# A change to a kernel

A Trainium2 kernel in raw Bass. Each change is traced through the code before it is run; then its result is given, and at the end why.

## The inputs

From the reference program:

~~~python
kernel_name = 'mk_dlrm_tower_d1_rec_r8_24e716'
~~~

The reference program's inputs, by name, type and shape:

~~~text
r_dense_features: float32 [512, 128]
ids: int32 [512, 26]
tbl_0: float32 [12500, 128]
tbl_1: float32 [1250, 128]
tbl_2: float32 [1250, 128]
tbl_3: float32 [1000, 128]
tbl_4: float32 [12500, 128]
tbl_5: float32 [125000, 128]
tbl_6: float32 [1250, 128]
tbl_7: float32 [12500, 128]
tbl_8: float32 [1250, 128]
tbl_9: float32 [1000, 128]
tbl_10: float32 [1000, 128]
tbl_11: float32 [1250, 128]
tbl_12: float32 [12500, 128]
tbl_13: float32 [12500, 128]
tbl_14: float32 [1250, 128]
tbl_15: float32 [1000, 128]
tbl_16: float32 [1000, 128]
tbl_17: float32 [1000, 128]
tbl_18: float32 [1250, 128]
tbl_19: float32 [12500, 128]
tbl_20: float32 [1250, 128]
tbl_21: float32 [1000, 128]
tbl_22: float32 [12500, 128]
tbl_23: float32 [12500, 128]
tbl_24: float32 [1000, 128]
tbl_25: float32 [1000, 128]
W_top1: float32 [607, 512]
b_top1: float32 [512]
W_top2: float32 [512, 256]
b_top2: float32 [256]
W_top3: float32 [256, 1]
~~~

## The kernel

This version passes the check below.

~~~python
from contextlib import ExitStack
import concourse.bass as bass
from concourse import mybir
F32 = mybir.dt.float32
F32R = mybir.dt.float32r
I32 = mybir.dt.int32
ALU = mybir.AluOpType
ACT = mybir.ActivationFunctionType
AX = mybir.AxisListType
P = 128
SLOTS = 32
ONEHOT = [10, 11, 16, 17, 18, 4]
DOTS_FROM = 20
GROUPS = [[[(0, 4)], [(19, 4)], [(23, 4)], [(4, 4)], [(12, 4)], [(8, 2)]],
          [[(0, 4)], [(19, 4)], [(23, 4)], [(5, 3)], [(12, 4)], [(8, 2)]]]
def features(group):
    return [f + k for f, n in group for k in range(n)]
ORDER = [
    "h h g0 h g1 h g2 h g3-5",
    "u0-1 h u2-3 g0 h g1 h g2 h g3 h g4-5",
    "u0-3 g0 h x0 l0:0 l1:0 g1 l2:0 l3:0 g2 e0 g3 d0-2:2 x1 l0:1 l1:1 g4 d3-5:2 l2:1 g5 l3:1 e1",
    "u0-3 p2 d0-5:3 g0 x2 l0:2 g1 l1:2 g2 l2:2 g3 l3:2 e2 g4 g5",
    "u0-3 p3 x3 l0-3:3 e3",
]
def half_of(m):
    n0 = len(ONEHOT) - 1
    return (0, m) if m < n0 else (1, m - n0)
def plan_steps():
    steps, hots = [], 0
    for t, line in enumerate(ORDER, -1):
        for word in line.split():
            kind, what = word[0], word[1:]
            what, _, tile = what.partition(":")
            first, _, last = what.partition("-")
            for n in range(int(first or 0), int(last or first or 0) + 1):
                if kind == "h":
                    steps.append(("hot", *half_of(hots)))
                    hots += 1
                else:
                    steps.append({"g": ("group", t + 1, n), "u": ("gram", t, n),
                                  "l": ("l1", int(tile or 0), n), "e": ("end", n),
                                  "d": ("dot", int(tile or 0), n), "p": ("pairs", n), "x": ("x", n)}[kind])
    return steps
def dlrm_tower(nc, dense, ids, tables, w1, b1, w2, b2, w3, out):
    B, D = dense.shape
    NF = len(tables) + 1
    N1, N2 = w2.shape
    T = B // P
    HT = T // 2
    HB = HT * P
    NCOL = NF - 1
    NQ = (NCOL + 3) // 4
    GB = 4
    UG = 8
    UB = GB * UG
    NU = P // UB
    GC = GB * NCOL
    BK = 512
    NOHS = (len(ONEHOT) - 1, len(ONEHOT))
    R8 = 8
    RP = tables[ONEHOT[0] - 1].shape[0] // R8
    NG = len(GROUPS[0])
    NPAIR = NF * (NF - 1) // 2
    ACT_ONLY = 1
    ND = 2
    ACT_CHUNKS = (2, 4, 7)
    OHB = 16
    RAW = 2
    gathered = [f for g in GROUPS[0] for f in features(g) if f]
    assert D == P and N1 == BK and sorted(gathered + ONEHOT[:-1]) == list(range(1, NF))
    assert all(tables[f - 1].shape[0] == R8 * RP for f in ONEHOT) and w1.shape[0] == 2 * D + NPAIR
    assert {f for g in GROUPS[1] for f in features(g) if f} == set(gathered) - set(ONEHOT)
    steps = plan_steps()
    banked = [s for s in steps if s[0] in ("hot", "group", "pairs")]
    def bank_of(s):
        return banked.index(s) % 2
    def stored_by_act(s):
        return s[0] != "group" or s[1] >= 1 or s[2] not in (0, 2)
    def stored_count(s):
        return sum(stored_by_act(b) == stored_by_act(s) for b in banked[:banked.index(s) + 1])
    def pair_row(i):
        return D + i * NF - i * (i + 1) // 2
    NB = N1 // P
    KF = 4
    FOLDED_ONES = 3 * P // 4 + NF - 1 - 4 * KF
    def folds():
        for r in range(4):
            at = P // 4 * r
            k, top = KF, 4 * KF + 1
            if r == 0:
                yield k, k + 1, at + top, NF - top, KF - 1, at
                yield k + 1, k + 2, at + top + 4, NF - top - 4, KF - 2, at
            else:
                yield k, k + 2, at + top, NF - top, KF - 2, at
            if 4 * (KF + 2) + r < NCOL:
                yield k + 2, k + 3, at + top + 8, NF - top - 8, KF - 3, at
    def fold_to(i):
        for k0, k1, src, _, to, at in folds():
            if k0 <= i // 4 < k1 and src // 32 == i % 4:
                return to + i // 4 - k0, at + 32 * (i % 4) + i + 1 - src
    assert all(m <= 4 * (to + k - k0) + at // 32 + 1 for k0, k1, _, m, to, at in folds() for k in range(k0, k1))
    PACKS = len(list(folds())) + 1
    NDOT = NF - 1 - DOTS_FROM
    PARTS = []
    for first, n in ((0, NDOT // 2), (NDOT // 2, NDOT - NDOT // 2)):
        PARTS.append((first, n, sum(NDOT - i for i in range(first, first + n)), P // 4 * len(PARTS)))
    ONES_AT = PARTS[1][3] + PARTS[1][2]
    NPD = ONES_AT + 1
    assert DOTS_FROM == 4 * KF + 4 and PARTS[0][2] <= 4 * KF + 1 and NPD - PARTS[1][3] <= 4 * KF + 2
    dot_rows = gathered.index(DOTS_FROM)
    assert gathered[dot_rows:dot_rows + NDOT + 1] == list(range(DOTS_FROM, NF))
    def dot_at(i):
        first, _, _, at = PARTS[i >= PARTS[1][0]]
        return at + sum(NDOT - k for k in range(first, i))
    def dots_done(t, i, a):
        def parts(m):
            return -(-(NDOT - m) // (NDOT // 2))
        return (t - ND) * sum(map(parts, range(NDOT))) + sum(map(parts, range(i))) + a // (NDOT // 2)
    def act_stores(t, q):
        return q >= (0, 2, 2, 2)[t]
    def act_builds(h, c):
        return h == 0 and c in ACT_CHUNKS
    def chunks_built(h, n, c, on_act):
        return sum(act_builds(a, k) == on_act
                   for a in range(h + 1) for m in range(NOHS[0] if a < h else n + 1)
                   for k in range(R8 if (a, m) != (h, n) else c + 1))
    def next_hot(s):
        m = s[1] * NOHS[0] + s[2] + 1
        return half_of(m) if m < sum(NOHS) else None
    def groups_of(t):
        return GROUPS[t // HT]
    def chunk_no(h, n, c):
        return (h * NOHS[0] + n) * R8 + c
    with ExitStack() as ctx:
        def sb(name, shape, dt=F32):
            return ctx.enter_context(nc.sbuf_tensor(name, shape, dt))
        def sem(name):
            return ctx.enter_context(nc.semaphore(name))
        ids_i = sb("ids_i", [P, T, NF - 1], I32)
        ids_f = sb("ids_f", [P, T, NF - 1])
        ids_t = sb("ids_t", [NF - 1, B], F32R)
        x_rows = sb("x_rows", [P, T, D])
        rows = sb("rows", [P, 2, len(gathered), D])
        emb_t = sb("emb_t", [P, T, P, SLOTS])
        z = sb("z", [P, 2, NQ, P])
        w_pair = sb("w_pair", [P, KF + 1, N1])
        w_fold = sb("w_fold", [P, KF, N1])
        prod = sb("prod", [P, NDOT // 2, D])
        dots = sb("dots", [P, 2, NPD])
        w_x = sb("w_x", [P, N1])
        w_2 = sb("w_2", [P, N1 // P, N2])
        w_3 = sb("w_3", [P, N2])
        b_2 = sb("b_2", [1, N2])
        b_2s = sb("b_2s", [1, 2, N2], F32R)
        ones = sb("ones", [1, P])
        ones_r = sb("ones_r", [1, P], F32R)
        zeros = sb("zeros", [P, 1])
        ident = sb("ident", [P, P])
        ident_r = sb("ident_r", [NF - 1, NF - 1], F32R)
        row_i = sb("row_i", [P, R8], I32)
        row_no = sb("row_no", [P, R8])
        neg_row = sb("neg_row", [P, R8])
        tab = sb("tab", [P, RAW, R8, D])
        tab_hi = sb("tab_hi", [P, NOHS[1], R8, D], F32R)
        tab_lo = sb("tab_lo", [P, NOHS[1], R8, D], F32R)
        hot = sb("hot", [P, OHB, HB], F32R)
        away = sb("away", [P, 2, HB])
        h1_t = sb("h1_t", [P, 2, NB, P])
        w_xb = h1_t[:, 1].rearrange("p c b -> p (c b)")
        h2w = sb("h2w", [P, N2])
        y = sb("y", [P, T])
        ps = ctx.enter_context(nc.psum_tensor("ps", [P, 8, BK], F32))
        ROT, GRAM, H = 0, 2, 6
        IDV, IDA = (2, 6), 4
        ids_in = sem("ids_in")
        x_in = sem("x_in")
        tab_in = [sem(f"tab_in{n}") for n in range(NOHS[1])]
        w_pair_in = sem("w_pair_in")
        w_fold_in = sem("w_fold_in")
        folded = [sem(f"folded{t}") for t in range(ND)]
        w_x_in = sem("w_x_in")
        w_2_in = sem("w_2_in")
        small_in = sem("small_in")
        rows_in = [[sem(f"rows_in{t}_{g}") for g in range(NG)] for t in range(T)]
        y_out = sem("y_out")
        zeros_ready = sem("zeros_ready")
        w_pair_zeroed = sem("w_pair_zeroed")
        ident_zeroed = sem("ident_zeroed")
        ident_ready = sem("ident_ready")
        row_i_ready = sem("row_i_ready")
        row_no_ready = sem("row_no_ready")
        pads_ready = sem("pads_ready")
        ids_f_ready = sem("ids_f_ready")
        ids_t_ps = sem("ids_t_ps")
        ids_t_ready = sem("ids_t_ready")
        w_x_ready = sem("w_x_ready")
        b_2_hi_ready = sem("b_2_hi_ready")
        b_2_ready = sem("b_2_ready")
        ids_bc_dve = sem("ids_bc_dve")
        ids_bc_act = sem("ids_bc_act")
        hi_ready = sem("hi_ready")
        lo_ready = sem("lo_ready")
        hot_dve = sem("hot_dve")
        away_ready = sem("away_ready")
        hot_act = sem("hot_act")
        hot_used = sem("hot_used")
        group_ps = sem("group_ps")
        stored_dve = sem("stored_dve")
        stored_act = sem("stored_act")
        gram_ps = sem("gram_ps")
        z_dve = sem("z_dve")
        z_act = sem("z_act")
        prod_ready = sem("prod_ready")
        dots_ready = sem("dots_ready")
        dots_ps = sem("dots_ps")
        l1_ps = sem("l1_ps")
        h1_ready = sem("h1_ready")
        l2_ps = sem("l2_ps")
        y_ready = sem("y_ready")
        def wait_stored(eng, s):
            eng.wait_ge(stored_act if stored_by_act(s) else stored_dve, stored_count(s))
        def wait_z(eng, units):
            eng.wait_ge(z_act, units)
            if units > ACT_ONLY * NU:
                eng.wait_ge(z_dve, units - ACT_ONLY * NU)
        def wait_z_free(eng, t):
            eng.wait_ge(l1_ps, (t - 1) * NB)
        def z_copies(t, u):
            bank = GRAM + 2 * (u % 2)
            for q in range(GB):
                for r in range(4):
                    cols = NCOL if t < ND else DOTS_FROM
                    nq = len(range(r, cols, 4))
                    src = ps[32 * q:32 * q + SLOTS, bank:bank + 2, 0:4 * GC].rearrange(
                        "p k (g c) -> p k g c", g=4)[:, :, :, q * NCOL + r:q * NCOL + cols:4]
                    dst = z[32 * r:32 * r + SLOTS, t % 2, 0:nq, u * UB:(u + 1) * UB].rearrange(
                        "p n (k g b) -> p k g b n", k=2, b=GB)[:, :, :, q, :]
                    yield q, src, dst
        def block_ps(c):
            return ps[:, H + c % 2, c // 2 * P:(c // 2 + 1) * P]
        def group_copies(s):
            _, t, g = s
            m = 0
            for f0, n in groups_of(t)[g]:
                yield (emb_t[:, t, :, f0:f0 + n],
                       ps[:, ROT + bank_of(s), m * P:(m + n) * P].rearrange("p (f b) -> p b f", f=n))
                m += n
        block = ctx.enter_context(nc.Block())
        @block.sync
        def _(sp):
            sp.dma_start(ids_i[:], ids.rearrange("(t p) f -> p t f", p=P)).then_inc(ids_in, 16)
            def load_table(n):
                if n >= RAW:
                    sp.wait_ge(lo_ready, n - RAW + 1)
                f = ONEHOT[n]
                sp.dma_start(tab[0:RP, n % RAW], tables[f - 1].rearrange("(p c) d -> p c d", c=R8)).then_inc(tab_in[n], 16)
            for n in range(NOHS[0]):
                load_table(n)
            sp.dma_start(w_x[:], w1[0:D, :]).then_inc(w_x_in, 16)
            sp.dma_start(w_xb, w1[D + NPAIR:, :]).then_inc(w_x_in, 16)
            sp.dma_start(w_2[:], w2.rearrange("(c p) n -> p c n", p=P)).then_inc(w_2_in, 16)
            sp.dma_start(b_2[:], b2.rearrange("(a n) -> a n", a=1)).then_inc(small_in, 16)
            sp.dma_start(w_3[:], w3.rearrange("n a -> a n").to_broadcast([P, N2])).then_inc(small_in, 16)
            sp.wait_ge(w_pair_zeroed, 1)
            for i in range(DOTS_FROM):
                at = 32 * (i % 4)
                sp.dma_start(w_pair[at + i + 1:at + NF, i // 4, :],
                             w1[pair_row(i):pair_row(i) + NF - 1 - i, :]).then_inc(w_pair_in, 16)
            for first, _, n, at in PARTS:
                w0 = pair_row(DOTS_FROM + first)
                sp.dma_start(w_pair[at:at + n, KF, :], w1[w0:w0 + n, :]).then_inc(w_pair_in, 16)
            sp.dma_start(w_pair[ONES_AT:NPD, KF, :], b1.rearrange("(a n) -> a n", a=1)).then_inc(w_pair_in, 16)
            load_table(NOHS[0])
            sp.wait_ge(w_pair_in, 16 * (DOTS_FROM + 3))
            sp.dma_start(w_fold[:], w_pair[:, 0:KF, :]).then_inc(w_fold_in, 16)
            sp.wait_ge(w_fold_in, 16)
            for i in range(4 * KF, NCOL):
                k, at = fold_to(i)
                sp.dma_start(w_fold[at:at + NF - 1 - i, k, :],
                             w1[pair_row(i):pair_row(i) + NF - 1 - i, :]).then_inc(w_fold_in, 16)
            sp.dma_start(w_fold[FOLDED_ONES:FOLDED_ONES + 1, KF - 1, :], b1.rearrange("(a n) -> a n", a=1)).then_inc(w_fold_in, 16)
            for t in range(ND):
                wait_z(sp, (t + 1) * NU)
                for k0, k1, src, m, to, at in folds():
                    sp.dma_start(z[at:at + m, t % 2, to:to + k1 - k0, :],
                                 z[src:src + m, t % 2, k0:k1, :]).then_inc(folded[t], 16)
                at = 32 * (NCOL % 4)
                sp.dma_start(z[FOLDED_ONES:FOLDED_ONES + 1, t % 2, KF - 1, :],
                             z[at:at + 1, t % 2, NQ - 1, :]).then_inc(folded[t], 16)
            for t in range(T):
                sp.wait_ge(y_ready, t + 1)
                sp.dma_start(out[t * P:(t + 1) * P, :], y[:, t:t + 1]).then_inc(y_out, 16)
            sp.wait_ge(y_out, 16 * T)
        @block.gpsimd
        def _(pool):
            nc.gpsimd.memset(ident[:], 0.0).then_inc(ident_zeroed, 1)
            nc.gpsimd.iota(row_i[:], pattern=[[1, R8]], base=0, channel_multiplier=R8).then_inc(row_i_ready, 1)
            pool.wait_ge(ident_zeroed, 1)
            nc.gpsimd.affine_select(out=ident[:], in_=ident[:], compare_op=ALU.not_equal, fill=1.0, base=0,
                                    pattern=[[-1, P]], channel_multiplier=1).then_inc(ident_ready, 1)
            pool.wait_ge(ids_in, 16)
            for t in range(T):
                if t >= 2:
                    pool.wait_ge(group_ps, (t - 1) * NG)
                for g, group in enumerate(groups_of(t)):
                    for f in features(group):
                        if f:
                            pool.indirect_dma_start(
                                out=rows[:, t % 2, gathered.index(f), :], out_offset=None, in_=tables[f - 1],
                                in_offset=bass.IndirectOffsetOnAxis(ids_i[:, t, f - 1:f], 0),
                            ).then_inc(rows_in[t][g], 16)
        @block.scalar
        def _(act):
            act.dma_start(x_rows[:], dense.rearrange("(t p) d -> p t d", p=P)).then_inc(x_in, 16)
            act.wait_ge(zeros_ready, 1)
            nc.scalar.copy(w_pair[:].rearrange("p k n -> p (k n)"),
                           zeros[:].to_broadcast([P, (KF + 1) * N1])).then_inc(w_pair_zeroed, 1)
            def split_hi(n):
                act.wait_ge(tab_in[n], 16)
                nc.scalar.copy(tab_hi[0:RP, n], tab[0:RP, n % RAW]).then_inc(hi_ready, 1)
            def build_hots(h, n):
                act.wait_ge(ids_bc_act, n + 1)
                def one_hot(c):
                    a = chunks_built(h, n, c, True)
                    act.wait_ge(away_ready, a)
                    k = chunk_no(h, n, c)
                    if k >= OHB:
                        act.wait_ge(hot_used, k - OHB + 1)
                    nc.scalar.activation(hot[0:RP, k % OHB], away[0:RP, a % 2], ACT.Relu, bias=1.0,
                                         scale=-1.0).then_inc(hot_act, 1)
                for m, c in enumerate(ACT_CHUNKS):
                    a = chunks_built(h, n, c, True)
                    if a == 1:
                        act.wait_ge(row_no_ready, 1)
                    if a > 2:
                        act.wait_ge(hot_act, a - 2)
                    nc.scalar.activation(away[0:RP, a % 2], ps[0:RP, IDA + n % 2, 0:HB], ACT.Abs,
                                         bias=neg_row[0:RP, c:c + 1]).then_inc(away_ready, 1)
                    if m:
                        one_hot(ACT_CHUNKS[m - 1])
                one_hot(ACT_CHUNKS[-1])
            def store_hot(s):
                _, h, n = s
                act.wait_ge(hot_used, chunk_no(h, n, R8 - 1) + 1)
                nc.scalar.copy(emb_t[:, h * HT:(h + 1) * HT, :, ONEHOT[n]],
                               ps[:, ROT + bank_of(s), 0:HB].rearrange("p (t b) -> p t b", t=HT)).then_inc(stored_act, 1)
            split_hi(0)
            build_hots(0, 0)
            split_hi(1)
            for s in steps:
                if s[0] == "hot":
                    ahead = next_hot(s)
                    if ahead and ahead[0] == 0:
                        build_hots(*ahead)
                        if ahead[1] + 1 < NOHS[0]:
                            split_hi(ahead[1] + 1)
                    if s == ("hot", 1, 2):
                        split_hi(NOHS[0])
                    store_hot(s)
                if s[0] == "group" and stored_by_act(s):
                    act.wait_ge(group_ps, s[1] * NG + s[2] + 1)
                    copies = list(group_copies(s))
                    for dst, src in copies[:-1]:
                        nc.scalar.copy(dst, src)
                    nc.scalar.copy(*copies[-1]).then_inc(stored_act, 1)
                elif s[0] == "gram":
                    _, t, u = s
                    act.wait_ge(gram_ps, t * NU + u + 1)
                    if u == 0 and t >= 2:
                        wait_z_free(act, t)
                    last = None
                    for q, src, dst in z_copies(t, u):
                        if act_stores(t, q):
                            last = nc.scalar.copy(dst, src)
                    last.then_inc(z_act, 1)
                elif s[0] == "pairs":
                    t = s[1]
                    act.wait_ge(dots_ps, t - ND + 1)
                    wait_z(act, (t + 1) * NU)
                    for _, _, n, at in PARTS:
                        n += at + n == ONES_AT
                        last = nc.scalar.copy(z[at:at + n, t % 2, KF, :], ps[at:at + n, ROT + bank_of(s), 0:P])
                    last.then_inc(stored_act, 1)
                elif s[0] == "l1":
                    _, t, c = s
                    if c == 0 and t >= 2:
                        act.wait_ge(l2_ps, t - 1)
                    act.wait_ge(l1_ps, t * NB + c + 1)
                    nc.scalar.activation(h1_t[:, t % 2, c], block_ps(c), ACT.Relu).then_inc(h1_ready, 1)
        @block.vector
        def _(dve):
            nc.vector.memset(zeros[:], 0.0).then_inc(zeros_ready, 1)
            nc.vector.memset(ones[:], 1.0)
            nc.vector.memset(emb_t[:, 0:HT, :, NF:], 0.0)
            dve.wait_ge(ids_in, 16)
            nc.vector.tensor_copy(ids_f[:], ids_i[:]).then_inc(ids_f_ready, 1)
            dve.wait_ge(ident_ready, 1)
            nc.vector.tensor_copy(ident_r[:], ident[0:NF - 1, 0:NF - 1])
            dve.wait_ge(row_i_ready, 1)
            nc.vector.tensor_scalar(neg_row[:], row_i[:], -1.0, None, ALU.mult)
            nc.vector.tensor_copy(row_no[:], row_i[:]).then_inc(row_no_ready, 1)
            dve.wait_ge(ids_t_ps, 1)
            nc.vector.tensor_copy(ids_t[:], ps[0:NF - 1, IDV[1], :]).then_inc(ids_t_ready, 1)
            dve.wait_ge(row_no_ready, 1)
            def split_lo(n):
                dve.wait_ge(hi_ready, n + 1)
                nc.vector.tensor_tensor(tab_lo[0:RP, n], tab[0:RP, n % RAW], tab_hi[0:RP, n].bitcast(F32),
                                        ALU.subtract).then_inc(lo_ready, 1)
            def build_hots(h, n):
                dve.wait_ge(ids_bc_dve, h * NOHS[0] + n + 1)
                for c in range(R8):
                    if h == 0 and c == 3:
                        split_lo(n)
                    if not act_builds(h, c):
                        k = chunk_no(h, n, c)
                        if k >= OHB:
                            dve.wait_ge(hot_used, k - OHB + 1)
                        nc.vector.tensor_scalar(hot[0:RP, k % OHB], ps[0:RP, IDV[h] + n % 2, 0:HB], row_no[0:RP, c:c + 1],
                                                None, ALU.is_equal).then_inc(hot_dve, 1)
            build_hots(0, 0)
            nc.vector.memset(emb_t[:, HT:, :, NF:], 0.0)
            nc.vector.memset(dots[:, :, PARTS[0][2]:PARTS[1][3]], 0.0)
            nc.vector.memset(dots[:, :, ONES_AT:], 1.0)
            at = 32 * (NCOL % 4)
            nc.vector.memset(z[at:at + 1, :, NQ - 1, :], 1.0).then_inc(pads_ready, 1)
            for s in steps:
                if s[0] == "hot":
                    if s == ("hot", 1, 3):
                        split_lo(NOHS[0])
                    if next_hot(s):
                        build_hots(*next_hot(s))
                elif s[0] == "group" and not stored_by_act(s):
                    dve.wait_ge(group_ps, s[1] * NG + s[2] + 1)
                    copies = list(group_copies(s))
                    for dst, src in copies[:-1]:
                        nc.vector.tensor_copy(dst, src)
                    nc.vector.tensor_copy(*copies[-1]).then_inc(stored_dve, 1)
                elif s[0] == "gram":
                    _, t, u = s
                    if (t, u) == (0, 0):
                        dve.wait_ge(w_x_in, 32)
                        nc.vector.tensor_tensor(w_x[:], w_x[:], w_xb, ALU.add).then_inc(w_x_ready, 1)
                        dve.wait_ge(small_in, 32)
                        nc.vector.tensor_copy(ones_r[:], ones[:])
                        nc.vector.tensor_copy(b_2s[:, 0], b_2[:]).then_inc(b_2_hi_ready, 1)
                        dve.wait_ge(b_2_hi_ready, 1)
                        nc.vector.tensor_tensor(b_2s[:, 1], b_2[:], b_2s[:, 0].bitcast(F32),
                                                ALU.subtract).then_inc(b_2_ready, 1)
                    if t < ACT_ONLY:
                        continue
                    dve.wait_ge(gram_ps, t * NU + u + 1)
                    if u == 0 and t >= 2:
                        wait_z_free(dve, t)
                    mine = [(dst, src) for q, src, dst in z_copies(t, u) if not act_stores(t, q)]
                    for dst, src in mine[:-1]:
                        nc.vector.tensor_copy(dst, src)
                    nc.vector.tensor_copy(*mine[-1]).then_inc(z_dve, 1)
                elif s[0] == "dot":
                    _, t, i = s
                    if i == 0:
                        for g, group in enumerate(groups_of(t)):
                            if max(features(group)) >= DOTS_FROM:
                                dve.wait_ge(rows_in[t][g], 16 * len(features(group)))
                    left = rows[:, t % 2, dot_rows + i:dot_rows + i + 1, :]
                    for a in range(0, NDOT - i, NDOT // 2):
                        n = min(NDOT // 2, NDOT - i - a)
                        if dots_done(t, i, a):
                            dve.wait_ge(dots_ready, dots_done(t, i, a))
                        right = dot_rows + i + 1 + a
                        nc.vector.tensor_tensor(prod[:, 0:n], left.to_broadcast([P, n, D]), rows[:, t % 2, right:right + n, :],
                                                ALU.mult).then_inc(prod_ready, 1)
                        dve.wait_ge(prod_ready, dots_done(t, i, a) + 1)
                        at = dot_at(i) + a
                        nc.vector.tensor_reduce(out=dots[:, t % 2, at:at + n], in_=prod[:, 0:n],
                                                axis=AX.X, op=ALU.add).then_inc(dots_ready, 1)
                elif s[0] == "end":
                    t = s[1]
                    dve.wait_ge(l2_ps, t + 1)
                    if t >= 1:
                        dve.wait_ge(y_ready, t)
                    nc.vector.scalar_tensor_tensor(out=h2w[:], in0=ps[:, H, BK - N2:], scalar=0.0, in1=w_3[:],
                                                   op0=ALU.max, op1=ALU.mult,
                                                   accum_out=y[:, t:t + 1]).then_inc(y_ready, 1)
        @block.tensor
        def _(pe):
            pe.wait_ge(ids_f_ready, 1)
            pe.wait_ge(ident_ready, 1)
            for t in range(T):
                last = nc.tensor.transpose(ps[0:NF - 1, IDV[1], t * P:(t + 1) * P], ids_f[:, t], ident[:])
            last.then_inc(ids_t_ps, 1)
            def broadcast_ids(h, n):
                f = ONEHOT[n] - 1
                picks = ident_r[:, f:f + 1].to_broadcast([NF - 1, P])
                if n >= 2:
                    pe.wait_ge(hot_dve, chunks_built(h, n - 2, R8 - 1, False))
                    if h == 0:
                        pe.wait_ge(hot_act, chunks_built(0, n - 2, R8 - 1, True))
                cols = ids_t[:, h * HB:(h + 1) * HB]
                nc.tensor.matmul(ps[:, IDV[h] + n % 2, 0:HB], picks, cols, start=True, stop=True).then_inc(ids_bc_dve, 1)
                if h == 0:
                    nc.tensor.matmul(ps[:, IDA + n % 2, 0:HB], picks, cols, start=True, stop=True).then_inc(ids_bc_act, 1)
            def wait_bank(s):
                k = banked.index(s)
                if k >= 2:
                    wait_stored(pe, banked[k - 2])
            def x_part(t, c):
                if t * NB + c >= 2:
                    pe.wait_ge(h1_ready, t * NB + c - 1)
                nc.tensor.matmul(block_ps(c), w_x[:, c * P:(c + 1) * P], emb_t[:, t, :, 0], start=True, stop=False)
            pe.wait_ge(ids_t_ready, 1)
            broadcast_ids(0, 0)
            broadcast_ids(0, 1)
            for s in steps:
                if s[0] == "hot":
                    _, h, n = s
                    wait_bank(s)
                    if h == 0 or n == NOHS[0]:
                        pe.wait_ge(hi_ready, n + 1)
                    bank = ps[:, ROT + bank_of(s), 0:HB]
                    for c in range(R8):
                        on_act = act_builds(h, c)
                        pe.wait_ge(hot_act if on_act else hot_dve, chunks_built(h, n, c, on_act))
                        one_hot = hot[0:RP, chunk_no(h, n, c) % OHB]
                        nc.tensor.matmul(bank, tab_hi[0:RP, n, c], one_hot, start=c == 0, stop=False)
                        if (h == 0 or n == NOHS[0]) and c == 0:
                            pe.wait_ge(lo_ready, n + 1)
                        nc.tensor.matmul(bank, tab_lo[0:RP, n, c], one_hot,
                                         start=False, stop=c == R8 - 1).then_inc(hot_used, 1)
                    m = h * NOHS[0] + n + 2
                    if m < sum(NOHS):
                        broadcast_ids(*half_of(m))
                elif s[0] == "group":
                    _, t, g = s
                    feats = features(groups_of(t)[g])
                    if 0 in feats:
                        pe.wait_ge(x_in, 16)
                    pe.wait_ge(rows_in[t][g], 16 * (len(feats) - (0 in feats)))
                    wait_bank(s)
                    for m, f in enumerate(feats):
                        src = rows[:, t % 2, gathered.index(f), :] if f else x_rows[:, t]
                        last = nc.tensor.transpose(ps[:, ROT + bank_of(s), m * P:(m + 1) * P], src, ident[:])
                    last.then_inc(group_ps, 1)
                elif s[0] == "gram":
                    _, t, u = s
                    if u == 0:
                        if t == 0:
                            pe.wait_ge(pads_ready, 1)
                        for b in [("group", t, g) for g in range(NG)] + [("hot", t // HT, NOHS[t // HT] - 1)]:
                            wait_stored(pe, b)
                        if t == 0:
                            pe.wait_ge(hot_dve, chunks_built(0, NOHS[0] - 1, R8 - 1, False))
                            pe.wait_ge(hot_act, chunks_built(0, NOHS[0] - 1, R8 - 1, True))
                    k = t * NU + u
                    if k >= 2:
                        wait_z(pe, k - 1)
                    for g in range(UG):
                        b0 = u * UB + g * GB
                        last = nc.tensor.matmul(ps[:, GRAM + 2 * (u % 2) + g // 4, g % 4 * GC:(g % 4 + 1) * GC],
                                                emb_t[:, t, b0:b0 + GB, :].rearrange("p b f -> p (b f)"),
                                                emb_t[:, t, b0:b0 + GB, 0:NCOL], start=True, stop=True)
                    last.then_inc(gram_ps, 1)
                elif s[0] == "pairs":
                    t = s[1]
                    pe.wait_ge(dots_ready, dots_done(t + 1, 0, 0))
                    wait_bank(s)
                    nc.tensor.transpose(ps[0:NPD, ROT + bank_of(s), 0:P], dots[:, t % 2], ident[:]).then_inc(dots_ps, 1)
                elif s[0] == "x":
                    t = s[1]
                    if t == 0:
                        pe.wait_ge(hot_dve, chunks_built(1, NOHS[1] - 1, R8 - 1, False))
                        pe.wait_ge(w_x_ready, 1)
                        pe.wait_ge(w_fold_in, 16 * (NCOL - 4 * KF + 2))
                    if t == ND:
                        pe.wait_ge(w_pair_in, 16 * (DOTS_FROM + 3))
                    x_part(t, 1)
                    if t >= 1:
                        pe.wait_ge(y_ready, t)
                    x_part(t, 0)
                elif s[0] == "l1":
                    _, t, c = s
                    cols = slice(c * P, (c + 1) * P)
                    if c >= 2:
                        x_part(t, c)
                    elif c == 0 and t < ND:
                        pe.wait_ge(folded[t], 16 * PACKS)
                    elif c == 0:
                        wait_z(pe, (t + 1) * NU)
                    weights, nk = (w_fold, KF) if t < ND else (w_pair, KF + 1)
                    for k in range(nk):
                        if (c, k) == (0, KF):
                            wait_stored(pe, ("pairs", t))
                        last = nc.tensor.matmul(block_ps(c), weights[:, k, cols], z[:, t % 2, k, :],
                                                start=False, stop=k == nk - 1)
                    last.then_inc(l1_ps, 1)
                elif s[0] == "end":
                    t = s[1]
                    if t == 0:
                        pe.wait_ge(w_2_in, 16)
                        pe.wait_ge(b_2_ready, 1)
                    sums = ps[:, H, BK - N2:]
                    pe.wait_ge(h1_ready, t * NB + NB - 1)
                    nc.tensor.matmul(sums, ones_r[:], b_2s[:, 0], start=True, stop=False)
                    nc.tensor.matmul(sums, ones_r[:], b_2s[:, 1], start=False, stop=False)
                    for c in range(NB):
                        pe.wait_ge(h1_ready, t * NB + c + 1)
                        last = nc.tensor.matmul(sums, h1_t[:, t % 2, c], w_2[:, c], start=False, stop=c == NB - 1)
                    last.then_inc(l2_ps, 1)
def kernel(**inputs):
    import numpy as _np
    import concourse.bacc as _bacc
    from concourse import mybir as _mybir
    from concourse.bass_utils import run_bass_kernel_spmd as _run
    nc = _bacc.Bacc("TRN2", target_bir_lowering=False, num_devices=1)
    arrays, aps = {}, {}
    tables = [f"tbl_{n}" for n in range(26)]
    for name in ["r_dense_features", "ids", *tables, "W_top1", "b_top1", "W_top2", "b_top2", "W_top3"]:
        a = _np.ascontiguousarray(inputs[name])
        arrays[f"in_{name}_dram"] = a
        aps[name] = nc.dram_tensor(f"in_{name}_dram", a.shape, _mybir.dt.from_np(a.dtype), kind="ExternalInput").ap()
    out = nc.dram_tensor("out_dram", (inputs["r_dense_features"].shape[0], 1), F32, kind="ExternalOutput").ap()
    dlrm_tower(nc, aps["r_dense_features"], aps["ids"], [aps[n] for n in tables], aps["W_top1"], aps["b_top1"],
               aps["W_top2"], aps["b_top2"], aps["W_top3"], out)
    r = _run(nc, [arrays], core_ids=[0])
    return r.results[0]["out_dram"]
~~~

## The check

Each version is built for the chip and then run in the instruction-level simulator with its race detector on. The run must end, and the outputs must be finite and agree with the reference within bounds. A version can fail by a data race, a semaphore race, a deadlock, NaN or inf, wrong values, a read of memory that it has not written, or a refusal by the build. The simulator fills memory that was never written with NaN and refuses most reads of bytes that still belong to an earlier tile.

## Change 1, to the kernel above

~~~diff
--- before.py
+++ after.py
@@ -18,9 +18,9 @@
 ORDER = [
     "h h g0 h g1 h g2 h g3-5",
     "u0-1 h u2-3 g0 h g1 h g2 h g3 h g4-5",
-    "u0-3 g0 h x0 l0:0 l1:0 g1 l2:0 l3:0 g2 e0 g3 d0-2:2 x1 l0:1 l1:1 g4 d3-5:2 l2:1 g5 l3:1 e1",
-    "u0-3 p2 d0-5:3 g0 x2 l0:2 g1 l1:2 g2 l2:2 g3 l3:2 e2 g4 g5",
-    "u0-3 p3 x3 l0-3:3 e3",
+    "u0-3 g0 h x0 l0:0 l1:0 g1 l2:0 l3:0 g2 e0 g3 d0-2:2 y0 x1 l0:1 l1:1 g4 d3-5:2 l2:1 g5 l3:1 e1",
+    "u0-3 y1 p2 d0-5:3 g0 x2 l0:2 g1 l1:2 g2 l2:2 g3 l3:2 e2 g4 y2 g5",
+    "u0-3 p3 x3 l0-3:3 e3 y3",
 ]
 def half_of(m):
     n0 = len(ONEHOT) - 1
@@ -38,7 +38,7 @@
                     hots += 1
                 else:
                     steps.append({"g": ("group", t + 1, n), "u": ("gram", t, n),
-                                  "l": ("l1", int(tile or 0), n), "e": ("end", n),
+                                  "l": ("l1", int(tile or 0), n), "e": ("end", n), "y": ("y", n),
                                   "d": ("dot", int(tile or 0), n), "p": ("pairs", n), "x": ("x", n)}[kind])
     return steps
 def dlrm_tower(nc, dense, ids, tables, w1, b1, w2, b2, w3, out):
@@ -81,6 +81,7 @@
     def pair_row(i):
         return D + i * NF - i * (i + 1) // 2
     NB = N1 // P
+    SPREAD = tables[ONEHOT[0] - 1].shape[0] // R8 // 16 * 16
     KF = 4
     FOLDED_ONES = 3 * P // 4 + NF - 1 - 4 * KF
     def folds():
@@ -149,11 +150,8 @@
         dots = sb("dots", [P, 2, NPD])
         w_x = sb("w_x", [P, N1])
         w_2 = sb("w_2", [P, N1 // P, N2])
-        w_3 = sb("w_3", [P, N2])
-        b_2 = sb("b_2", [1, N2])
-        b_2s = sb("b_2s", [1, 2, N2], F32R)
-        ones = sb("ones", [1, P])
-        ones_r = sb("ones_r", [1, P], F32R)
+        w_3 = sb("w_3", [P, N2 // P])
+        b_2 = sb("b_2", [P, N2 // P])
         zeros = sb("zeros", [P, 1])
         ident = sb("ident", [P, P])
         ident_r = sb("ident_r", [NF - 1, NF - 1], F32R)
@@ -167,8 +165,8 @@
         away = sb("away", [P, 2, HB])
         h1_t = sb("h1_t", [P, 2, NB, P])
         w_xb = h1_t[:, 1].rearrange("p c b -> p (c b)")
-        h2w = sb("h2w", [P, N2])
-        y = sb("y", [P, T])
+        h2_t = sb("h2_t", [P, N2 // P, P])
+        y = sb("y", [1, P, T])
         ps = ctx.enter_context(nc.psum_tensor("ps", [P, 8, BK], F32))
         ROT, GRAM, H = 0, 2, 6
         IDV, IDA = (2, 6), 4
@@ -194,8 +192,6 @@
         ids_t_ps = sem("ids_t_ps")
         ids_t_ready = sem("ids_t_ready")
         w_x_ready = sem("w_x_ready")
-        b_2_hi_ready = sem("b_2_hi_ready")
-        b_2_ready = sem("b_2_ready")
         ids_bc_dve = sem("ids_bc_dve")
         ids_bc_act = sem("ids_bc_act")
         hi_ready = sem("hi_ready")
@@ -216,6 +212,9 @@
         l1_ps = sem("l1_ps")
         h1_ready = sem("h1_ready")
         l2_ps = sem("l2_ps")
+        h2_act = sem("h2_act")
+        h2_dve = sem("h2_dve")
+        y_ps = sem("y_ps")
         y_ready = sem("y_ready")
         def wait_stored(eng, s):
             eng.wait_ge(stored_act if stored_by_act(s) else stored_dve, stored_count(s))
@@ -236,6 +235,9 @@
                     dst = z[32 * r:32 * r + SLOTS, t % 2, 0:nq, u * UB:(u + 1) * UB].rearrange(
                         "p n (k g b) -> p k g b n", k=2, b=GB)[:, :, :, q, :]
                     yield q, src, dst
+        def h2_ps(m):
+            return ps[:, H + m, BK - N2:BK - N2 + P]
+        Y_PS = ps[:, H, BK - P:BK]
         def block_ps(c):
             return ps[:, H + c % 2, c // 2 * P:(c // 2 + 1) * P]
         def group_copies(s):
@@ -248,19 +250,22 @@
         block = ctx.enter_context(nc.Block())
         @block.sync
         def _(sp):
-            sp.dma_start(ids_i[:], ids.rearrange("(t p) f -> p t f", p=P)).then_inc(ids_in, 16)
+            sp.dma_start(ids_i[:], ids.rearrange("(p t) f -> p t f", p=P)).then_inc(ids_in, 16)
             def load_table(n):
                 if n >= RAW:
                     sp.wait_ge(lo_ready, n - RAW + 1)
                 f = ONEHOT[n]
-                sp.dma_start(tab[0:RP, n % RAW], tables[f - 1].rearrange("(p c) d -> p c d", c=R8)).then_inc(tab_in[n], 16)
+                lines = tables[f - 1].rearrange("(p c) d -> p c d", c=R8)
+                for p0, p1 in ((0, SPREAD), (SPREAD, RP)):
+                    sp.dma_start(tab[p0:p1, n % RAW], lines[p0:p1]).then_inc(tab_in[n], 16)
             for n in range(NOHS[0]):
                 load_table(n)
             sp.dma_start(w_x[:], w1[0:D, :]).then_inc(w_x_in, 16)
             sp.dma_start(w_xb, w1[D + NPAIR:, :]).then_inc(w_x_in, 16)
             sp.dma_start(w_2[:], w2.rearrange("(c p) n -> p c n", p=P)).then_inc(w_2_in, 16)
-            sp.dma_start(b_2[:], b2.rearrange("(a n) -> a n", a=1)).then_inc(small_in, 16)
-            sp.dma_start(w_3[:], w3.rearrange("n a -> a n").to_broadcast([P, N2])).then_inc(small_in, 16)
+            with nc.allow_non_contiguous_dma(reason="two short columns"):
+                sp.dma_start(b_2[:], b2.rearrange("(m p) -> p m", p=P)).then_inc(small_in, 16)
+                sp.dma_start(w_3[:], w3.rearrange("(m p) a -> p (m a)", p=P)).then_inc(small_in, 16)
             sp.wait_ge(w_pair_zeroed, 1)
             for i in range(DOTS_FROM):
                 at = 32 * (i % 4)
@@ -287,10 +292,9 @@
                 at = 32 * (NCOL % 4)
                 sp.dma_start(z[FOLDED_ONES:FOLDED_ONES + 1, t % 2, KF - 1, :],
                              z[at:at + 1, t % 2, NQ - 1, :]).then_inc(folded[t], 16)
-            for t in range(T):
-                sp.wait_ge(y_ready, t + 1)
-                sp.dma_start(out[t * P:(t + 1) * P, :], y[:, t:t + 1]).then_inc(y_out, 16)
-            sp.wait_ge(y_out, 16 * T)
+            sp.wait_ge(y_ready, T)
+            sp.dma_start(out.rearrange("b a -> a b"), y[:].rearrange("a p t -> a (p t)")).then_inc(y_out, 16)
+            sp.wait_ge(y_out, 16)
         @block.gpsimd
         def _(pool):
             nc.gpsimd.memset(ident[:], 0.0).then_inc(ident_zeroed, 1)
@@ -311,12 +315,12 @@
                             ).then_inc(rows_in[t][g], 16)
         @block.scalar
         def _(act):
-            act.dma_start(x_rows[:], dense.rearrange("(t p) d -> p t d", p=P)).then_inc(x_in, 16)
+            act.dma_start(x_rows[:], dense.rearrange("(p t) d -> p t d", p=P)).then_inc(x_in, 16)
             act.wait_ge(zeros_ready, 1)
             nc.scalar.copy(w_pair[:].rearrange("p k n -> p (k n)"),
                            zeros[:].to_broadcast([P, (KF + 1) * N1])).then_inc(w_pair_zeroed, 1)
             def split_hi(n):
-                act.wait_ge(tab_in[n], 16)
+                act.wait_ge(tab_in[n], 32)
                 nc.scalar.copy(tab_hi[0:RP, n], tab[0:RP, n % RAW]).then_inc(hi_ready, 1)
             def build_hots(h, n):
                 act.wait_ge(ids_bc_act, n + 1)
@@ -384,13 +388,24 @@
                 elif s[0] == "l1":
                     _, t, c = s
                     if c == 0 and t >= 2:
-                        act.wait_ge(l2_ps, t - 1)
+                        act.wait_ge(l2_ps, 2 * (t - 1))
                     act.wait_ge(l1_ps, t * NB + c + 1)
                     nc.scalar.activation(h1_t[:, t % 2, c], block_ps(c), ACT.Relu).then_inc(h1_ready, 1)
+                elif s[0] == "end":
+                    t = s[1]
+                    if t == 0:
+                        act.wait_ge(small_in, 32)
+                    act.wait_ge(l2_ps, 2 * t + 1)
+                    if t >= 1:
+                        act.wait_ge(y_ps, t)
+                    nc.scalar.activation(h2_t[:, 0], h2_ps(0), ACT.Relu, bias=b_2[:, 0:1]).then_inc(h2_act, 1)
+                elif s[0] == "y":
+                    t = s[1]
+                    act.wait_ge(y_ps, t + 1)
+                    nc.scalar.copy(y[:, :, t], Y_PS[0:1]).then_inc(y_ready, 1)
         @block.vector
         def _(dve):
             nc.vector.memset(zeros[:], 0.0).then_inc(zeros_ready, 1)
-            nc.vector.memset(ones[:], 1.0)
             nc.vector.memset(emb_t[:, 0:HT, :, NF:], 0.0)
             dve.wait_ge(ids_in, 16)
             nc.vector.tensor_copy(ids_f[:], ids_i[:]).then_inc(ids_f_ready, 1)
@@ -440,12 +455,6 @@
                     if (t, u) == (0, 0):
                         dve.wait_ge(w_x_in, 32)
                         nc.vector.tensor_tensor(w_x[:], w_x[:], w_xb, ALU.add).then_inc(w_x_ready, 1)
-                        dve.wait_ge(small_in, 32)
-                        nc.vector.tensor_copy(ones_r[:], ones[:])
-                        nc.vector.tensor_copy(b_2s[:, 0], b_2[:]).then_inc(b_2_hi_ready, 1)
-                        dve.wait_ge(b_2_hi_ready, 1)
-                        nc.vector.tensor_tensor(b_2s[:, 1], b_2[:], b_2s[:, 0].bitcast(F32),
-                                                ALU.subtract).then_inc(b_2_ready, 1)
                     if t < ACT_ONLY:
                         continue
                     dve.wait_ge(gram_ps, t * NU + u + 1)
@@ -475,12 +484,12 @@
                                                 axis=AX.X, op=ALU.add).then_inc(dots_ready, 1)
                 elif s[0] == "end":
                     t = s[1]
-                    dve.wait_ge(l2_ps, t + 1)
+                    if t == 0:
+                        dve.wait_ge(small_in, 32)
+                    dve.wait_ge(l2_ps, 2 * t + 2)
                     if t >= 1:
-                        dve.wait_ge(y_ready, t)
-                    nc.vector.scalar_tensor_tensor(out=h2w[:], in0=ps[:, H, BK - N2:], scalar=0.0, in1=w_3[:],
-                                                   op0=ALU.max, op1=ALU.mult,
-                                                   accum_out=y[:, t:t + 1]).then_inc(y_ready, 1)
+                        dve.wait_ge(y_ps, t)
+                    nc.vector.tensor_scalar(h2_t[:, 1], h2_ps(1), b_2[:, 1:2], 0.0, ALU.add, ALU.max).then_inc(h2_dve, 1)
         @block.tensor
         def _(pe):
             pe.wait_ge(ids_f_ready, 1)
@@ -572,9 +581,9 @@
                         pe.wait_ge(w_fold_in, 16 * (NCOL - 4 * KF + 2))
                     if t == ND:
                         pe.wait_ge(w_pair_in, 16 * (DOTS_FROM + 3))
-                    x_part(t, 1)
                     if t >= 1:
                         pe.wait_ge(y_ready, t)
+                    x_part(t, 1)
                     x_part(t, 0)
                 elif s[0] == "l1":
                     _, t, c = s
@@ -596,15 +605,21 @@
                     t = s[1]
                     if t == 0:
                         pe.wait_ge(w_2_in, 16)
-                        pe.wait_ge(b_2_ready, 1)
-                    sums = ps[:, H, BK - N2:]
-                    pe.wait_ge(h1_ready, t * NB + NB - 1)
-                    nc.tensor.matmul(sums, ones_r[:], b_2s[:, 0], start=True, stop=False)
-                    nc.tensor.matmul(sums, ones_r[:], b_2s[:, 1], start=False, stop=False)
-                    for c in range(NB):
-                        pe.wait_ge(h1_ready, t * NB + c + 1)
-                        last = nc.tensor.matmul(sums, h1_t[:, t % 2, c], w_2[:, c], start=False, stop=c == NB - 1)
-                    last.then_inc(l2_ps, 1)
+                    for m in range(N2 // P):
+                        for c in range(NB):
+                            if m == 0:
+                                pe.wait_ge(h1_ready, t * NB + max(c + 1, NB - 1))
+                            last = nc.tensor.matmul(h2_ps(m), w_2[:, c, m * P:(m + 1) * P], h1_t[:, t % 2, c],
+                                                    start=c == 0, stop=c == NB - 1)
+                        last.then_inc(l2_ps, 1)
+                elif s[0] == "y":
+                    t = s[1]
+                    if t == 0:
+                        pe.wait_ge(small_in, 32)
+                    pe.wait_ge(h2_act, t + 1)
+                    nc.tensor.matmul(Y_PS, w_3[:, 0:1].to_broadcast([P, P]), h2_t[:, 0], start=True, stop=False)
+                    pe.wait_ge(h2_dve, t + 1)
+                    nc.tensor.matmul(Y_PS, w_3[:, 1:2].to_broadcast([P, P]), h2_t[:, 1], start=False, stop=True).then_inc(y_ps, 1)
 def kernel(**inputs):
     import numpy as _np
     import concourse.bacc as _bacc
~~~

### Trace

1. Hunks in order.
- ORDER gains steps `y0`..`y3`; `plan_steps` maps "y".
- `SPREAD` is added.
- `w_3` and `b_2` become [P, N2//P]; `b_2s`, `ones`, `ones_r` go.
- `h2w` becomes `h2_t` [P, N2//P, P]; `y` becomes [1, P, T].
- Semaphores `b_2_hi_ready`, `b_2_ready` go; `h2_act`, `h2_dve`, `y_ps` come.
- `h2_ps(m)` and `Y_PS` name parts of banks 6 and 7.
- `ids`, `dense` and the output use row p*T+t. Each table load becomes two DMAs, and `tab_in` is awaited at 32.
- `b_2` and `w_3` are loaded as short columns. The output becomes one DMA.
- ACT gets "end" and "y" branches and its `l2_ps` wait is doubled.
- DVE loses the bias split and gets bias plus relu.
- PE: the `y_ready` wait moves before `x_part(t, 1)`; "end" produces transposed sums; "y" is new.

2. Sizes. The slices `t*P` into a 512-column bank and four ORDER tiles give T=4, HB=256. The columns `w_3[:, 0:1]` and `1:2` fit N2=256. `h2_ps(0)` is bank 6 columns 256:384, `h2_ps(1)` bank 7 columns 256:384, `Y_PS` bank 6 columns 384:512. `block_ps` uses columns 0:256 of both. No bytes overlap.

3. Does a `start=True` clear an open group's bits? By the Trainium skill's page on PSUM, it clears a whole bank in the written quadrants. In "end", blocks 0..3 are all stopped. `h2_ps(0)` runs c=0..3 before `h2_ps(1)` opens in the other bank. In "y", `Y_PS` opens and closes with nothing between. y0 precedes x1, y1 precedes x2, y2 sits between e2 and x3, y3 is last. No l1 group is open at any of them.

4. Bank 6 and 7 against readers.
- End, m=0, c=0 waits `h1_ready` at t*4+3, so ACT has finished blocks 0, 1, 2. Block 3 is in bank 7 and may still be read, while PE writes bank 6.
- c=3 waits t*4+4, which clears bank 7 before m=1.
- ACT reads `h2_ps(0)` after `l2_ps` 2t+1, while PE writes bank 7. DVE reads bank 7 after 2t+2.
- "y" writes bank 6 after `h2_act` t+1; it does not disturb DVE in bank 7.
- ACT reads `Y_PS` after `y_ps` t+1. The next PE write to bank 6 is `x_part(t+1, 0)`, after `y_ready` t+1. For `x_part(t+1, 1)` in bank 7, DVE's read was passed by `pe.wait_ge(h2_dve, t + 1)` in program order.
- Bank 6/7 one-hot id broadcasts end before x0, by its `hot_dve` wait.

5. Does any engine stop for ever? First trip: PE runs e0, g3, y0, x1. ACT runs e0 (`l2_ps` 1), stores g3, then y0 (`y_ps` 1). DVE runs e0 (`l2_ps` 2) before `d0-2:2`. PE's g3 bank wait is for g1's store, already earlier on ACT. y0 gets `h2_act` 1 and `h2_dve` 1, and x1 gets `y_ready` 1 from ACT's y0. Middle: e1 precedes u0-3 on all three; ACT finishes its four gram copies, and PE reaches y1 after issuing u3. At e2 both writers need `y_ps` 2, given by y1. Later: PE g4, y2, g5; ACT stores g4, then y2; x3 needs `y_ready` 3. Last: y3 gives 4, and SP waits T=4. No cycle.

6. Buffer reuse. `h2_t` is overwritten at t≥1 only after `y_ps` t, incremented by the second "y" matmul of the preceding tile. `h1_t[:, 0]` is overwritten at t=2 after `l2_ps` 2, meaning both m passes of e0; t=3 waits 4. `w_xb` in `h1_t[:, 1]` is read by DVE before `w_x_ready`, which PE passes at x0, before ACT's first write for t=1.

7. Removed waits. `b_2_ready` guarded only `b_2s` and `ones_r`, both gone. `pads_ready` still covers memsets of `emb_t` and the ones in `z`. `small_in` 32 now stands on ACT, DVE and PE before their first reads; only the full sum of both DMAs is awaited. No remaining line names `ones` or `b_2s`.

8. Table split. `SPREAD` is RP rounded down to 16. If RP is a multiple of 16, the second DMA is empty. The two writes are disjoint and `tab_in` at 32 means both landed. Slot reuse waits `lo_ready` n-1, and DVE's subtraction itself followed `hi_ready`.

9. Row order. ids tile t, partition p is row 4p+t; `ids_t` column t*P+p holds the same; gathers use `ids_i[:, t]`; `x_rows[:, t]` matches. Output `y[0, p, t]` flattens to 4p+t. Consistent with `out`.

10. Values. `w_2[:, c, mP:]` as stationary gives W2ᵀ·h1, with N2 unit m*128+p on partition p. `b_2` is "(m p) -> p m", `w_3` likewise. ACT computes relu(x+b), DVE (x+b) max 0. The stationary broadcast of `w_3` yields the dot product on every output partition; partition 0 is copied. No rounding to F32R is left there, so precision does not fall.

11. Legality. Could merging `(m a)` fail, as m has stride 128? The a dimension has size 1, so the result is a plain [1, 128]-stepped pattern; the builder's code is not printed. The single-element runs sit inside `allow_non_contiguous_dma`. A stride-0 stationary already occurs in `picks`. A [P,1] fp32 scalar beside an immediate is legal for VectorE, and PSUM is its only tensor input. ACT writes one SBUF partition from PSUM, allowed. SBUF shrinks: about 6 KiB leaves, 3 KiB arrives, `y` taking 2 KiB.

12. Forecast: it should pass. The riskiest new access is ACT's read of `Y_PS` in bank 6 against the next tile's `x_part`; the moved `pe.wait_ge(y_ready, t)` closes it. What remains is a refused rearrange, not shown by the printed lines.

Verdict before the run: it passes the check (chance of passing: 85 in 100).

### Result

The version passed the check. It also gave the right result on a Trainium2 chip.

## Why change 1 passed

A near version failed with a data race:

~~~text
PsumBankConflict: PSUM bank conflict (core 0): Activation READ(ps) and the earlier PE WRITE(ps) both use PSUM bank 6, partitions 0-31, and nothing orders them: the earlier instruction is PE instruction #338 and engine Activation is only synchronized with PE instructions through #327.
Prior Instruction I-1697 :  PE Matmult wait:S[h1_ready]>=2 out=[dt.float32@ps_set+3328:[[4096, 128], [1, 128]]] in=[dt.float32@h1_t_set+128:[[1024, 128], [1, 128]], dt.float32@w_2_set+256:[[1024, 128], [1, 128]]] start_tensor_calc=False stop_tensor_calc=False tile_size=(128, 128) tile_position=(0, 0) 
[cut]
~~~

From that version to this one:

~~~diff
--- before.py
+++ after.py
@@ -237,6 +237,6 @@
                     yield q, src, dst
         def h2_ps(m):
-            return ps[:, H, BK - N2 + m * P:BK - N2 + (m + 1) * P]
-        Y_PS = ps[:, H + 1, BK - P:BK]
+            return ps[:, H + m, BK - N2:BK - N2 + P]
+        Y_PS = ps[:, H, BK - P:BK]
         def block_ps(c):
             return ps[:, H + c % 2, c // 2 * P:(c // 2 + 1) * P]
@@ -609,5 +609,5 @@
                         for c in range(NB):
                             if m == 0:
-                                pe.wait_ge(h1_ready, t * NB + c + 1)
+                                pe.wait_ge(h1_ready, t * NB + max(c + 1, NB - 1))
                             last = nc.tensor.matmul(h2_ps(m), w_2[:, c, m * P:(m + 1) * P], h1_t[:, t % 2, c],
                                                     start=c == 0, stop=c == NB - 1)
~~~

The tightest spot is bank 6 while PE begins "end". ACT may still be draining the layer-1 blocks: `block_ps(c)` puts blocks 0 and 2 in bank 6, 1 and 3 in bank 7. `h2_ps(0)` also lies in bank 6, on other columns, which does not help: the Trainium skill's PSUM page says two engines in one bank and quadrant collide even on disjoint columns.

This version waits `max(c + 1, NB - 1)`, so PE's first write comes after `h1_ready` 4t+3, when blocks 0, 1 and 2 have been read. Block 3 may still be being read, but in bank 7; `h2_ps(1)` starts only after the c=3 wait of 4t+4.

The near version waited only `c + 1`. Its message names a PE write at offset 3328 (bank 6, column 256) with `w_2_set+256` (c=1, m=0), waiting `h1_ready` >= 2. The unordered ACT read is likely that of block 2, whose end needs 3.

That version also put both `h2_ps` halves in bank 6, where ACT's read of half 0 could meet PE's writes of half 1 (not run as a separate fault). `H + m` separates them, and `Y_PS`, moved to bank 6, stays clear of DVE's read in bank 7.

The trace in hindsight. The forecast was right. Step 4 decided it: it took the first wait as t*4+3, placed block 3 in bank 7 and cleared bank 7 before m=1. That is the near version's fault, closed by the right line, although step 12 named the `Y_PS` read as riskiest instead.

Step 5 is false in "ACT finishes its four gram copies". For t=2, `act_stores` takes q 2 and 3 with four r each: 8 copies per unit, 32 over four units. The order argument is unaffected.

Step 11 rested on an unprinted matter, the builder's handling of the `(m a)` rearrange. The pass settles that the build accepts the split and the rearrange.

To carry over. When new matmul outputs are placed in unused columns of PSUM banks that another engine is still draining, check for each bank which block's read the first write's wait count covers, by bank rather than by column.
